# First full version of the layernorm and graph-attention layer: four hand-synchronised phases, with softmax weights factored into two masked matmuls per head

A Trainium2 kernel in raw Bass, reviewed for correctness before it was run.

## The reference

~~~python
import numpy as np
import jax
import jax.numpy as jnp
def _softmax(x, axis=-1):
    return jax.nn.softmax(x, axis=axis)
def _gelu(x):
    return jax.nn.gelu(x, approximate=True)
def _silu(x):
    return jax.nn.silu(x)
def _sigmoid(x):
    return jax.nn.sigmoid(x)
def _layernorm(x, axis=-1, eps=1e-5):
    m = jnp.mean(x, axis=axis, keepdims=True)
    v = jnp.var(x, axis=axis, keepdims=True)
    return (x - m) / jnp.sqrt(v + eps)
def _scatter_add(tgt, idx, src, axis=0):
    return tgt.at[idx].add(src)
def _segment_sum(src, seg, n):
    return jax.ops.segment_sum(src, seg, n)
kernel_name = 'mk_adj_preln_d1_adj_1024_094b8a'
def setup_inputs(seed: int = 0):
    np.random.seed(seed)
    _w = jnp.asarray
    def _rec_inputs():
        import jax
        import jax.numpy as jnp
        _gk = jax.random.key(seed)
        x = -0.0002928 + 1 * jax.random.normal(jax.random.fold_in(_gk, 1), (4096, 1024), jnp.float32)
        _a = jax.random.bernoulli(jax.random.fold_in(_gk, 2), 0.00390625, (4096, 4096))
        _a = jnp.logical_or(_a, jnp.swapaxes(_a, -1, -2))
        _a = jnp.logical_or(_a, jnp.eye(4096, dtype=bool))
        _af = _a.astype(jnp.float32)
        adj = _af
        return x, adj
    x, adj = _rec_inputs()
    def _L0_gnn_setup():
        import jax, jax.numpy as jnp
        import numpy as np
        N = 4096
        D_IN = 1024
        H = 16
        DH = D_IN // H
        ALPHA = 0.2
        MASK_VAL = -65500.0
        key = jax.random.key(seed)
        ks = jax.random.split(key, 7)
        x = jax.random.normal(ks[0], (N, D_IN), dtype=jnp.float32)
        adj = jax.random.randint(ks[1], (N, N), 0, 2).astype(jnp.float32)
        s = 1.0 / np.sqrt(D_IN)
        W_seq = jax.random.normal(ks[2], (D_IN, D_IN), dtype=jnp.float32) * s
        a1 = jax.random.normal(ks[3], (DH,), dtype=jnp.float32) / np.sqrt(DH)
        a2 = jax.random.normal(ks[4], (DH,), dtype=jnp.float32) / np.sqrt(DH)
        W_out = jax.random.normal(ks[5], (D_IN, D_IN), dtype=jnp.float32) * s
        b_out = jax.random.normal(ks[6], (D_IN,), dtype=jnp.float32) * 0.01
        return {'x': x, 'adj': adj, 'W_seq': W_seq, 'a1': a1, 'a2': a2, 'W_out': W_out, 'b_out': b_out}
    _L0_gnn_all = _L0_gnn_setup()
    _L0_gnn_in = {k: v for k, v in _L0_gnn_all.items() if k in ('W_seq', 'a1', 'a2', 'W_out', 'b_out', )}
    del _L0_gnn_all
    return {
        "x": x,
        "adj": adj,
        "L0_gnn_W_seq": _L0_gnn_in["W_seq"],
        "L0_gnn_a1": _L0_gnn_in["a1"],
        "L0_gnn_a2": _L0_gnn_in["a2"],
        "L0_gnn_W_out": _L0_gnn_in["W_out"],
        "L0_gnn_b_out": _L0_gnn_in["b_out"],
    }
def reference(x, adj, L0_gnn_W_seq, L0_gnn_a1, L0_gnn_a2, L0_gnn_W_out, L0_gnn_b_out):
    import jax
    import jax.numpy as jnp
    def _L0_gnn_ref(x, adj, W_seq, a1, a2, W_out, b_out):
        import jax, jax.numpy as jnp
        import numpy as np
        N = 4096
        D_IN = 1024
        H = 16
        DH = D_IN // H
        ALPHA = 0.2
        MASK_VAL = -65500.0
        seq = (x @ W_seq).reshape(N, H, DH)
        score1 = jnp.einsum('nhd,d->hn', seq, a1)
        score2 = jnp.einsum('nhd,d->hn', seq, a2)
        scores = score1[:, :, None] + score2[:, None, :]
        scores = jax.nn.leaky_relu(scores, negative_slope=ALPHA)
        scores = scores + (1.0 - adj)[None, :, :] * MASK_VAL
        attn = jax.nn.softmax(scores, axis=-1)
        hidden = jnp.einsum('hij,jhd->ihd', attn, seq).reshape(N, D_IN)
        hidden = hidden @ W_out + b_out
        return jax.nn.elu(hidden)
    h = jnp.maximum(_layernorm(x, axis=-1), 0.0)
    x = x + _L0_gnn_ref(h, adj, L0_gnn_W_seq, L0_gnn_a1, L0_gnn_a2, L0_gnn_W_out, L0_gnn_b_out)
    return x
_drawn_inputs = setup_inputs
def setup_inputs(seed=0):
    import zlib
    import numpy as np
    out = dict(_drawn_inputs(seed))
    spreads = {}
    factors = {'L0_gnn_a1': 3.409, 'L0_gnn_b_out': 6.555}
    for name, (base, spread) in spreads.items():
        noise = np.random.default_rng([zlib.crc32(name.encode()), seed]).standard_normal(out[name].shape)
        drawn = base * np.exp(spread * noise) if base else spread * noise
        out[name] = jnp.asarray(drawn.astype(out[name].dtype))
    for name, factor in factors.items():
        out[name] = (out[name] * factor).astype(out[name].dtype)
    return out
~~~

## The kernel

A first version; none has passed the check yet.

The kernel computes layernorm, relu and the projection, transposes the adjacency into bytes that hold fp8 1.0 (0x38), and forms the two scores per head. Because `exp(leaky(a+b))` factors on each side of `a+b > 0`, each head needs only two 0/1 masks multiplied with pre-weighted values. The values are split into fp16 high and low parts to keep near-fp32 accuracy, and the row factors and the denominator are applied afterwards. A final phase does the output projection, elu and residual, with every engine ordered by explicit semaphores.

~~~python
from contextlib import ExitStack
import concourse.bass as bass
from concourse import mybir
F32 = mybir.dt.float32
F16 = mybir.dt.float16
BF16 = mybir.dt.bfloat16
F8 = mybir.dt.float8e4
U8 = mybir.dt.uint8
I8 = mybir.dt.int8
U32 = mybir.dt.uint32
ALU = mybir.AluOpType
ACT = mybir.ActivationFunctionType
AX_X = mybir.AxisListType.X
RMAX = bass.bass_isa.ReduceOp.max
P = 128
ALPHA = 0.2
EPS = 1e-5
ONE_F8 = 0x38
LO_SCALE = 4096.0
E_SCALE = 64.0
def build(nc, x, adj, w_seq, a1, a2, w_out, b_out, out):
    N, D = x.shape
    DH = a1.shape[0]
    H = D // DH
    T = N // P
    K = D // P
    BANK = 512
    NY = D // BANK
    Q = 4
    QJ = T // Q
    IG = 8
    GI = IG * P
    NG = T // IG
    J = 4
    C = T // J
    M1_SLOTS, M0_SLOTS = 4, 2
    DC = DH + 1
    NV = 4 * DC
    QT = T // NG
    PK = 5 * T
    ON_DVE = (0, 3, 4, 5, 6, 7)
    assert T % IG == 0 and QT * NG == T and NV <= BANK
    seq_d = nc.dram_tensor("seq_by_head", (H, P, T, DH), F32, kind="Internal").ap()
    pack_d = nc.dram_tensor("pack_by_head", (H, P, PK), F32, kind="Internal").ap()
    arow_d = nc.dram_tensor("a_by_head", (H, N), F32, kind="Internal").ap()
    hid_d = nc.dram_tensor("hidden", (N, D), F32, kind="Internal").ap()
    def tools(ctx):
        return (lambda name, shape, dt: ctx.enter_context(nc.sbuf_tensor(name, shape, dt)),
                lambda name, shape, dt: ctx.enter_context(nc.psum_tensor(name, shape, dt)),
                lambda name: ctx.enter_context(nc.semaphore(name)))
    def identity(pool, tile, zeroed, made):
        pool.memset(tile[:], 0.0).then_inc(zeroed, 1)
        pool.wait_ge(zeroed, 1)
        pool.affine_select(out=tile[:], in_=tile[:], compare_op=ALU.not_equal, fill=1.0, base=0,
                           pattern=[[-1, P]], channel_multiplier=1).then_inc(made, 1)
    def project(adjT, A, B):
        with ExitStack() as ctx:
            sb, ps, sem = tools(ctx)
            w = sb("w_seq_sb", [P, K, D], F32)
            x_in = sb("x_in", [P, D], F32)
            xn = sb("xn", [P, D], F32)
            hT = sb("hT", [P, 2, K, P], F32)
            seq = sb("seq", [P, H, DH], F32)
            prod = sb("prod", [P, H, DH], F32)
            adj_in = sb("adj_in", [P, Q, QJ * P], F32)
            ident = sb("ident", [P, P], F32)
            ident16 = sb("ident16", [P, P], BF16)
            a12 = sb("a12", [P, 2, DH], F32)
            stats = sb("stats", [P, 2, 6], F32)
            mv = sb("mv", [P, 2], F32)
            var = sb("var", [P, 1], F32)
            std = sb("std", [P, 1], F32)
            rstd = sb("rstd", [P, 1], F32)
            xT_ps = ps("xT_ps", [P, K, P], F32)
            y_ps = ps("y_ps", [P, 2, D], F32)
            adj_ps = ps("adj_ps", [P, 2, QJ, P], BF16)
            w_loaded = sem("w_loaded")
            a12_loaded = sem("a12_loaded")
            x_loaded = sem("x_loaded")
            adj_loaded = [sem(f"adj_loaded{q}") for q in range(Q)]
            adj_turned = sem("adj_turned")
            adj_bank_free = sem("adj_bank_free")
            zeroed, zeroed16 = sem("zeroed"), sem("zeroed16")
            ident_made = sem("ident_made")
            stats_made = sem("stats_made")
            stats_seen = sem("stats_seen")
            mv_made = sem("mv_made")
            var_made = sem("var_made")
            std_made = sem("std_made")
            rstd_made = sem("rstd_made")
            xn_made = sem("xn_made")
            xT_done = sem("xT_done")
            hT_made = sem("hT_made")
            y_done = sem("y_done")
            seq_made = sem("seq_made")
            seq_stored = sem("seq_stored")
            prod_made = sem("prod_made")
            score_made = sem("score_made")
            block = ctx.enter_context(nc.Block())
            @block.sync
            def _(sp):
                sp.dma_start(x_in[:], x[0:P, :]).then_inc(x_loaded, 16)
                sp.dma_start(w[:], w_seq.rearrange("(k p) n -> p k n", p=P)).then_inc(w_loaded, 16)
                sp.dma_start(a12[:, 0, :], a1.partition_broadcast(P)).then_inc(a12_loaded, 16)
                sp.dma_start(a12[:, 1, :], a2.partition_broadcast(P)).then_inc(a12_loaded, 16)
                with sp.Fori(0, T) as t:
                    for q in range(Q):
                        sp.wait_ge(adj_turned, Q * t + q + 1)
                        sp.dma_start(adj_in[:, q, :], adj[bass.ts(t, P), q * QJ * P:(q + 1) * QJ * P]
                                     ).then_inc(adj_loaded[q], 16)
                        if q == 1:
                            sp.wait_ge(xn_made, t + 1)
                            sp.dma_start(x_in[:], x[bass.ts((t + 1) % T, P), :]).then_inc(x_loaded, 16)
            @block.gpsimd
            def _(pool):
                identity(pool, ident, zeroed, ident_made)
                identity(pool, ident16, zeroed16, ident_made)
            @block.vector
            def _(dve):
                def norm(t):
                    dve.wait_ge(x_loaded, 16 * (t + 1))
                    for n in range(2):
                        dve.bn_stats(stats[:, n, :], x_in[:, n * D // 2:(n + 1) * D // 2]).then_inc(stats_made, 1)
                    dve.wait_ge(stats_made, 2 * (t + 1))
                    dve.sem_inc(stats_seen, 1)
                    dve.wait_ge(xn_made, t)
                    dve.sem_inc(stats_seen, 1)
                    dve.bn_aggr(mv[:], stats[:]).then_inc(mv_made, 1)
                    dve.wait_ge(mv_made, t + 1)
                    dve.tensor_scalar(var[:], mv[:, 1:2], EPS, None, ALU.add).then_inc(var_made, 1)
                    dve.wait_ge(std_made, t + 1)
                    dve.reciprocal(rstd[:], std[:]).then_inc(rstd_made, 1)
                    dve.wait_ge(rstd_made, t + 1)
                    dve.wait_ge(xT_done, 2 * t)
                    dve.tensor_scalar(xn[:], x_in[:], mv[:, 0:1], rstd[:], ALU.subtract, ALU.mult
                                      ).then_inc(xn_made, 1)
                dve.sem_inc(seq_made, 2)
                norm(0)
                dve.wait_ge(a12_loaded, 32)
                with dve.Fori(0, T // 2) as tp:
                    for s in range(2):
                        t = 2 * tp + s
                        norm(t + 1)
                        dve.wait_ge(y_done, t + 3)
                        dve.wait_ge(seq_stored, 16 * t)
                        dve.tensor_copy(seq[:].rearrange("p h d -> p (h d)"), y_ps[:, s, :]).then_inc(seq_made, 1)
                        dve.wait_ge(seq_made, t + 3)
                        for n, S in enumerate((A, B)):
                            dve.wait_ge(score_made, 2 * t + n)
                            dve.tensor_tensor(prod[:], seq[:],
                                              a12[:, n:n + 1, :].to_broadcast([P, H, DH]), ALU.mult
                                              ).then_inc(prod_made, 1)
                            dve.wait_ge(prod_made, 2 * t + n + 1)
                            dve.tensor_reduce(S[:, bass.ds(t, 1), :], prod[:], AX_X, ALU.add
                                              ).then_inc(score_made, 1)
            @block.scalar
            def _(act):
                def root(t):
                    act.wait_ge(var_made, t + 1)
                    act.activation(std[:], var[:], ACT.Sqrt).then_inc(std_made, 1)
                def take_h(t, s):
                    act.wait_ge(y_done, t + 1)
                    for n in range(2):
                        act.wait_ge(xT_done, 2 * t + n + 1)
                        act.activation(hT[:, s, n * K // 2:(n + 1) * K // 2, :],
                                       xT_ps[:, n * K // 2:(n + 1) * K // 2, :], ACT.Relu
                                       ).then_inc(hT_made, 1)
                def take_adj(t, q):
                    act.wait_ge(adj_turned, Q * (t + 1) + q + 1)
                    act.activation(adjT[:, q * QJ:(q + 1) * QJ, bass.ts(t, P)], adj_ps[:, q % 2, :, :],
                                   ACT.Copy, scale=float(ONE_F8)).then_inc(adj_bank_free, 1)
                act.sem_inc(adj_bank_free, 2)
                root(0)
                take_h(0, 0)
                with act.Fori(0, T // 2) as tp:
                    for s in range(2):
                        t = 2 * tp + s
                        root(t + 1)
                        take_adj(t, 0)
                        take_adj(t, 1)
                        take_h(t + 1, 1 - s)
                        take_adj(t, 2)
                        take_adj(t, 3)
                        act.wait_ge(seq_made, t + 3)
                        act.dma_start(seq_d[:, :, bass.ds(t, 1), :].rearrange("h p t d -> p h (t d)"), seq[:]
                                      ).then_inc(seq_stored, 16)
                act.wait_ge(seq_stored, 16 * T)
            @block.tensor
            def _(pe):
                def turn_x(t):
                    pe.wait_ge(xn_made, t + 1)
                    pe.wait_ge(hT_made, 2 * t)
                    for k in range(K):
                        i = pe.transpose(xT_ps[:, k, :], xn[:, k * P:(k + 1) * P], ident[:])
                        if k % (K // 2) == K // 2 - 1:
                            i.then_inc(xT_done, 1)
                def turn_adj(t, q):
                    pe.wait_ge(adj_loaded[q], 16 * (t + 1))
                    pe.wait_ge(adj_bank_free, Q * t + q + 1)
                    upper = adj_in[:, q, :].bitcast(BF16).rearrange("p (j c two) -> p j c two", j=QJ, two=2)
                    for j in range(QJ):
                        i = pe.transpose(adj_ps[:, q % 2, j, :], upper[:, j, :, 1], ident16[:])
                    i.then_inc(adj_turned, 1)
                pe.sem_inc(y_done, 2)
                pe.sem_inc(adj_turned, Q)
                pe.wait_ge(ident_made, 2)
                turn_x(0)
                pe.wait_ge(w_loaded, 16)
                with pe.Fori(0, T // 2) as tp:
                    for s in range(2):
                        t = 2 * tp + s
                        turn_adj(t, 0)
                        turn_adj(t, 1)
                        pe.wait_ge(seq_made, t + 1)
                        for k in range(K):
                            if k % (K // 2) == 0:
                                pe.wait_ge(hT_made, 2 * t + 2 * k // K + 1)
                            if k == K // 2:
                                turn_x(t + 1)
                            for n in range(NY):
                                i = pe.matmul(y_ps[:, s, n * BANK:(n + 1) * BANK], hT[:, s, k, :],
                                              w[:, k, n * BANK:(n + 1) * BANK], start=k == 0, stop=k == K - 1)
                        i.then_inc(y_done, 1)
                        turn_adj(t, 2)
                        turn_adj(t, 3)
    def factors(A, B):
        with ExitStack() as ctx:
            sb, ps, sem = tools(ctx)
            ident = sb("ident_f", [P, P], F32)
            top = sb("top", [P, H], F32)
            bmax = sb("bmax", [P, H], F32)
            diff = sb("diff", [P, H, T], F32)
            z = sb("z", [P, H, T], F32)
            zlo = sb("zlo", [P, H, T], F32)
            zhi = sb("zhi", [P, H, T], F32)
            e = sb("e", [P, 2, H, T], F32)
            pack = sb("pack", [P, H, PK], F32)
            aT = sb("aT", [H, N], F32)
            aT_ps = ps("aT_ps", [P, 2, BANK], F32)
            zeroed, ident_made = sem("zeroed_f"), sem("ident_made_f")
            top_made, bmax_made = sem("top_made"), sem("bmax_made")
            args_made = sem("args_made")
            e_made, pack_made = sem("e_made"), sem("pack_made")
            aT_done, aT_taken = sem("aT_done"), sem("aT_taken")
            stored = sem("factors_stored")
            block = ctx.enter_context(nc.Block())
            @block.gpsimd
            def _(pool):
                identity(pool, ident, zeroed, ident_made)
                pool.wait_ge(top_made, 1)
                pool.partition_all_reduce(bmax[:], top[:], P, RMAX).then_inc(bmax_made, 1)
            @block.vector
            def _(dve):
                def heads_first(S):
                    return S[:].rearrange("p t h -> p h t")
                dve.tensor_reduce(top[:], heads_first(B), AX_X, ALU.max).then_inc(top_made, 1)
                dve.tensor_scalar(pack[:, :, 0:T], heads_first(B), -1.0, None, ALU.mult).then_inc(pack_made, 1)
                dve.wait_ge(bmax_made, 1)
                wide = bmax[:].unsqueeze(2).to_broadcast([P, H, T])
                dve.tensor_tensor(diff[:], heads_first(B), wide, ALU.subtract).then_inc(args_made, 1)
                dve.tensor_tensor(z[:], heads_first(A), wide, ALU.add).then_inc(args_made, 1)
                dve.wait_ge(args_made, 2)
                dve.tensor_scalar(zlo[:], z[:], 0.0, 1.0 - ALPHA, ALU.min, ALU.mult).then_inc(args_made, 1)
                dve.tensor_scalar(zhi[:], z[:], 0.0, ALPHA - 1.0, ALU.max, ALU.mult).then_inc(args_made, 1)
                dve.wait_ge(e_made, 2)
                for n in range(2):
                    dve.tensor_scalar(pack[:, :, (n + 1) * T:(n + 2) * T], e[:, n, :, :], E_SCALE * LO_SCALE,
                                      None, ALU.mult).then_inc(pack_made, 1)
            @block.tensor
            def _(pe):
                pe.wait_ge(ident_made, 1)
                for g in range(T // 4):
                    if g >= 2:
                        pe.wait_ge(aT_taken, g - 1)
                    for n in range(4):
                        i = pe.transpose(aT_ps[0:H, g % 2, n * P:(n + 1) * P], A[:, 4 * g + n, :], ident[:])
                    i.then_inc(aT_done, 1)
            @block.scalar
            def _(act):
                for g in range(T // 4):
                    act.wait_ge(aT_done, g + 1)
                    act.activation(aT[:, g * BANK:(g + 1) * BANK], aT_ps[0:H, g % 2, :], ACT.Copy
                                   ).then_inc(aT_taken, 1)
                act.wait_ge(args_made, 4)
                act.activation(e[:, 0], diff[:], ACT.Exp).then_inc(e_made, 1)
                act.activation(e[:, 1], diff[:], ACT.Exp, scale=ALPHA).then_inc(e_made, 1)
                F = pack[:, :, 3 * T:5 * T].rearrange("p h (t two) -> p h t two", two=2)
                act.activation(F[:, :, :, 0], zlo[:], ACT.Exp).then_inc(pack_made, 1)
                act.activation(F[:, :, :, 1], zhi[:], ACT.Exp).then_inc(pack_made, 1)
            @block.sync
            def _(sp):
                sp.wait_ge(aT_taken, T // 4)
                sp.dma_start(arow_d, aT[:]).then_inc(stored, 16)
                sp.wait_ge(pack_made, 5)
                sp.dma_start(pack_d.rearrange("h p c -> p h c"), pack[:]).then_inc(stored, 16)
                sp.wait_ge(stored, 32)
    def attend(adjT):
        with ExitStack() as ctx:
            sb, ps, sem = tools(ctx)
            arow = sb("arow", [P, 2, GI], F32)
            m1 = sb("m1", [P, M1_SLOTS, J, GI], F8)
            m0 = sb("m0", [P, M0_SLOTS, J, GI], F8)
            vals = sb("vals", [P, 2, T, 2, 2, DC], F16)
            pack = sb("pack_h", [P, 2, PK], F32)
            seq1 = sb("seq1", [P, QT, DC], F32)
            prod = sb("prod_v", [P, 2, QT, DC], F32)
            lo_part = sb("lo_part", [P, 2, 2, 2, DC], F32)
            side = sb("side", [P, IG, 2, DC], F32)
            both, hid = side[:, :, 0, :], side[:, :, 1, 0:DH]
            rden = sb("rden", [P, IG, 1], F32)
            acc = ps("acc", [P, IG, BANK], F32)
            pack_loaded = [sem(f"pack_loaded{n}") for n in range(2)]
            seq_loaded = sem("seq_loaded")
            arow_loaded = [sem(f"arow_loaded{n}") for n in range(2)]
            ones_made = sem("ones_made")
            prod_made = sem("prod_v_made")
            hi_made = sem("hi_made")
            vals_made = sem("vals_made")
            above_act = sem("above_act")
            above_dve = sem("above_dve")
            m1_made = sem("m1_made")
            m0_made = sem("m0_made")
            masks_used = sem("masks_used")
            waits_passed = sem("waits_passed")
            acc_done = sem("acc_done")
            lo_taken = sem("lo_taken")
            acc_free = sem("acc_free")
            sides_scaled = sem("sides_scaled")
            both_made = sem("both_made")
            rden_made = sem("rden_made")
            hid_made = sem("hid_made")
            hid_stored = sem("hid_stored")
            block = ctx.enter_context(nc.Block())
            def head(hp, s, ahead):
                return (2 * hp + s + ahead) % H
            @block.sync
            def _(sp):
                def load_seq(h, q):
                    sp.dma_start(seq1[:, :, 0:DH], seq_d[bass.ds(h, 1), :, q * QT:(q + 1) * QT, :]
                                 .rearrange("h p t d -> (h p) t d")).then_inc(seq_loaded, 16)
                def load_pack(h, slot):
                    sp.dma_start(pack[:, slot, :], pack_d[bass.ds(h, 1), :, :].rearrange("h p c -> (h p) c")
                                 ).then_inc(pack_loaded[slot], 16)
                def load_arow(h, g, slot):
                    sp.dma_start(arow[:, slot, :], arow_d[bass.ds(h, 1), g * GI:(g + 1) * GI]
                                 .rearrange("h n -> (h n)").partition_broadcast(P)).then_inc(arow_loaded[slot], 16)
                load_pack(0, 0)
                load_arow(0, 0, 0)
                for q in range(NG):
                    if q:
                        sp.wait_ge(prod_made, 2 * q)
                    load_seq(0, q)
                with sp.Fori(0, H // 2) as hp:
                    for s in range(2):
                        for g in range(NG):
                            n = (2 * hp + s) * NG + g
                            if g == 0:
                                sp.wait_ge(hid_made, n)
                                load_pack(head(hp, s, 1), 1 - s)
                            sp.wait_ge(m1_made, C * n)
                            load_arow(head(hp, s, (g + 1) // NG), (g + 1) % NG, (g + 1) % 2)
                            sp.wait_ge(prod_made, 2 * (n + NG))
                            load_seq(head(hp, s, 1), g)
                            sp.wait_ge(hid_made, n + 1)
                            sp.dma_start(hid_d[g * GI:(g + 1) * GI, :]
                                         .rearrange("(t p) c -> p t c", p=P)[:, :, bass.ts(2 * hp + s, DH)],
                                         hid).then_inc(hid_stored, 16)
                sp.wait_ge(hid_stored, 16 * H * NG)
                for slot in range(2):
                    sp.wait_ge(pack_loaded[slot], 16 * (H // 2 + 1 - slot))
                    sp.wait_ge(arow_loaded[slot], 16 * (H * NG // 2 + 1 - slot))
            @block.scalar
            def _(act):
                def compare(hp, s, g, c):
                    hs, gs = (s + (g // NG)) % 2, g % NG
                    grp = (2 * hp + s) * NG + g
                    n = grp * C + c
                    act.wait_ge(masks_used, n + 1)
                    if c == 0:
                        act.wait_ge(arow_loaded[gs % 2], 16 * ((2 * hp + s) * (NG // 2) + g // 2 + 1))
                    for j in range(J - (c in ON_DVE)):
                        i = act.activation(m1[:, c % M1_SLOTS, j, :].bitcast(I8), arow[:, gs % 2, :], ACT.Sign,
                                           bias=pack[:, hs, c * J + j:c * J + j + 1], scale=-1.0)
                    i.then_inc(above_act, 1)
                def hi(q, slot, qq, e):
                    act.wait_ge(prod_made, 2 * q + e + 1)
                    act.activation(vals[:, slot, qq * QT:(qq + 1) * QT, e, 0, :], prod[:, e, :, :], ACT.Copy,
                                   scale=1.0 / LO_SCALE).then_inc(hi_made, 1)
                act.wait_ge(pack_loaded[0], 16)
                act.sem_inc(acc_free, 4)
                for q in range(NG):
                    for e in range(2):
                        hi(q, 0, q, e)
                for c in range(C // 2):
                    compare(0, 0, 0, c)
                with act.Fori(0, H // 2) as hp:
                    for s in range(2):
                        for g in range(NG):
                            n = (2 * hp + s) * NG + g
                            for c in range(C // 2, C):
                                compare(hp, s, g, c)
                                if c in (C // 2 + 1, C // 2 + 2):
                                    if g == 0 and c == C // 2 + 1:
                                        act.wait_ge(masks_used, M1_SLOTS + C * n)
                                    hi(n + NG, 1 - s, g, c - C // 2 - 1)
                            if g == NG - 1:
                                act.wait_ge(pack_loaded[1 - s], 16 * (hp + 1 + s))
                            compare(hp, s, g + 1, 0)
                            compare(hp, s, g + 1, 1)
                            for p in range(IG // 2):
                                if p < IG // 2 - 1:
                                    act.wait_ge(acc_done, 3 * n + p + 1)
                                else:
                                    act.wait_ge(masks_used, M1_SLOTS + C * (n + 1))
                                act.wait_ge(acc_free, 4 * n + p + 3)
                                acc4 = acc[:, 2 * p:2 * p + 2, 0:NV].rearrange("p b (m x d) -> p b m x d", m=2, x=2)
                                act.activation(lo_part[:, p % 2], acc4[:, :, :, 1, :], ACT.Copy,
                                               scale=1.0 / LO_SCALE).then_inc(lo_taken, 1)
                            compare(hp, s, g + 1, 2)
                            compare(hp, s, g + 1, 3)
            @block.vector
            def _(dve):
                def compare(hp, s, g, c):
                    hs, gs = (s + (g // NG)) % 2, g % NG
                    n = ((2 * hp + s) * NG + g) * C + c
                    dve.wait_ge(masks_used, n + 1)
                    dve.wait_ge(arow_loaded[gs % 2], 16 * ((2 * hp + s) * (NG // 2) + g // 2 + 1))
                    dve.tensor_scalar(m1[:, c % M1_SLOTS, J - 1, :].bitcast(U8), arow[:, gs % 2, :],
                                      pack[:, hs, c * J + J - 1:c * J + J], 255.0, ALU.is_gt, ALU.mult
                                      ).then_inc(above_dve, 1)
                def adj_bits(g, c):
                    return adjT[:, c * J:(c + 1) * J, (g % NG) * GI:(g % NG + 1) * GI].bitcast(U32)
                def mask1(hp, s, g, c):
                    grp = (2 * hp + s) * NG + g
                    n = grp * C + c
                    if c in ON_DVE:
                        compare(hp, s, g, c)
                        dve.wait_ge(above_dve, grp * len(ON_DVE) + ON_DVE.index(c) + 1)
                    dve.wait_ge(above_act, n + 1)
                    m = m1[:, c % M1_SLOTS].bitcast(U32)
                    dve.tensor_tensor(m, m, adj_bits(g, c), ALU.bitwise_and).then_inc(m1_made, 1)
                def mask0(hp, s, g, c):
                    n = ((2 * hp + s) * NG + g) * C + c
                    dve.wait_ge(m1_made, n + 1)
                    dve.wait_ge(masks_used, n + 1 + M1_SLOTS - M0_SLOTS)
                    dve.tensor_tensor(m0[:, c % M0_SLOTS].bitcast(U32), m1[:, c % M1_SLOTS].bitcast(U32),
                                      adj_bits(g, c), ALU.bitwise_xor).then_inc(m0_made, 1)
                def prepare(q, slot, qq, e):
                    E = pack[:, slot, (e + 1) * T + qq * QT:(e + 1) * T + (qq + 1) * QT]
                    dve.wait_ge(seq_loaded, 16 * (q + 1))
                    if not isinstance(q, int) or q:
                        dve.wait_ge(vals_made, 2 * q + e - 1)
                    dve.tensor_tensor(prod[:, e], seq1[:], E.unsqueeze(2).to_broadcast([P, QT, DC]), ALU.mult
                                      ).then_inc(prod_made, 1)
                def lo(q, slot, qq, e):
                    v = vals[:, slot, qq * QT:(qq + 1) * QT, e]
                    dve.wait_ge(prod_made, 2 * q + e + 1)
                    dve.wait_ge(hi_made, 2 * q + e + 1)
                    dve.scalar_tensor_tensor(v[:, :, 1, :], v[:, :, 0, :], -LO_SCALE, prod[:, e], ALU.mult, ALU.add
                                             ).then_inc(vals_made, 1)
                def take(n, p):
                    acc4 = acc[:, 2 * p:2 * p + 2, 0:NV].rearrange("p b (m x d) -> p b m x d", m=2, x=2)
                    dve.wait_ge(lo_taken, 4 * n + p + 1)
                    dve.tensor_tensor(side[:, 2 * p:2 * p + 2], lo_part[:, p % 2], acc4[:, :, :, 0, :], ALU.add
                                      ).then_inc(acc_free, 1)
                dve.memset(seq1[:, :, DH:DC], 1.0).then_inc(ones_made, 1)
                dve.wait_ge(ones_made, 1)
                dve.wait_ge(pack_loaded[0], 16)
                for q in range(NG):
                    for e in range(2):
                        prepare(q, 0, q, e)
                    for e in range(2):
                        lo(q, 0, q, e)
                for c in range(C // 2):
                    mask1(0, 0, 0, c)
                    if c < M0_SLOTS:
                        mask0(0, 0, 0, c)
                for c in range(M0_SLOTS, C // 2):
                    mask0(0, 0, 0, c)
                with dve.Fori(0, H // 2) as hp:
                    for s in range(2):
                        for g in range(NG):
                            n = (2 * hp + s) * NG + g
                            if g == 0:
                                dve.wait_ge(pack_loaded[1 - s], 16 * (hp + 1 + s))
                            for k, c in enumerate(range(C // 2, C)):
                                mask1(hp, s, g, c)
                                if k == 0:
                                    prepare(n + NG, 1 - s, g, 0)
                                if k == 1:
                                    prepare(n + NG, 1 - s, g, 1)
                                mask0(hp, s, g, c)
                                if k == 2:
                                    lo(n + NG, 1 - s, g, 0)
                                if k == 3:
                                    lo(n + NG, 1 - s, g, 1)
                            mask1(hp, s, g + 1, 0)
                            mask0(hp, s, g + 1, 0)
                            mask1(hp, s, g + 1, 1)
                            dve.wait_ge(hid_stored, 16 * n)
                            for p in range(IG // 2):
                                take(n, p)
                            mask0(hp, s, g + 1, 1)
                            F = pack[:, s, 3 * T + 2 * IG * g:3 * T + 2 * IG * (g + 1)]
                            dve.wait_ge(acc_free, 4 * n + 8)
                            side_m = side[:].rearrange("p b m d -> p (b m) d")
                            dve.tensor_tensor(side_m, side_m, F.unsqueeze(2).to_broadcast([P, 2 * IG, DC]),
                                              ALU.mult).then_inc(sides_scaled, 1)
                            mask1(hp, s, g + 1, 2)
                            dve.wait_ge(sides_scaled, n + 1)
                            dve.tensor_tensor(both, side[:, :, 0, :], side[:, :, 1, :], ALU.add
                                              ).then_inc(both_made, 1)
                            mask0(hp, s, g + 1, 2)
                            dve.wait_ge(both_made, n + 1)
                            dve.reciprocal(rden[:], both[:, :, DH:DC]).then_inc(rden_made, 1)
                            mask1(hp, s, g + 1, 3)
                            dve.wait_ge(rden_made, n + 1)
                            dve.tensor_tensor(hid, both[:, :, 0:DH], rden[:].to_broadcast([P, IG, DH]), ALU.mult
                                              ).then_inc(hid_made, 1)
                            mask0(hp, s, g + 1, 3)
            @block.tensor
            def _(pe):
                pe.sem_inc(masks_used, M1_SLOTS)
                with pe.Fori(0, H // 2) as hp:
                    for s in range(2):
                        with pe.Fori(0, NG) as g:
                            n = (2 * hp + s) * NG + g
                            pe.wait_ge(vals_made, 2 * NG * (2 * hp + s + 1))
                            for c in range(C):
                                pe.wait_ge(m0_made, C * n + c + 1)
                                pe.sem_inc(waits_passed, 1)
                                for j in range(J):
                                    v = vals[:, s, c * J + j].rearrange("p m x d -> p m (x d)")
                                    first, last = c == 0 and j == 0, c == C - 1 and j == J - 1
                                    for t in range(IG):
                                        if first and t % 2 == 0:
                                            pe.wait_ge(acc_free, 4 * n + t // 2 + 1)
                                            pe.sem_inc(waits_passed, 1)
                                        for m, mask in enumerate((m1, m0)):
                                            slot = c % (M0_SLOTS if m else M1_SLOTS)
                                            i = pe.matmul(acc[:, t, m * 2 * DC:(m + 1) * 2 * DC],
                                                          mask[:, slot, j, t * P:(t + 1) * P], v[:, m, :],
                                                          start=first and m == 0, stop=last and m == 1,
                                                          skip_group_check=True)
                                        if last and t % 2 == 1 and t < IG - 1:
                                            i.then_inc(acc_done, 1)
                                i.then_inc(masks_used, 1)
                pe.wait_ge(masks_used, M1_SLOTS + C * NG * H)
                pe.sem_inc(masks_used, C // 2)
    def output():
        with ExitStack() as ctx:
            sb, ps, sem = tools(ctx)
            w = sb("w_out_sb", [P, K, D], F32)
            h_in = sb("h_in", [P, 2, D], F32)
            x_in = sb("x_in_o", [P, 2, D], F32)
            bias = sb("bias", [P, D], F32)
            ident = sb("ident_o", [P, P], F32)
            hT = sb("hT_o", [P, 2, K, P], F32)
            y = sb("y", [P, D], F32)
            low = sb("low", [P, D], F32)
            ex = sb("ex", [P, 2, D], F32)
            high = sb("high", [P, D], F32)
            res = sb("res", [P, 2, D], F32)
            hT_ps = ps("hT_ps", [P, K, P], F32)
            y_ps = ps("y_ps_o", [P, 2, D], F32)
            w_loaded, bias_loaded = sem("w_out_loaded"), sem("bias_loaded")
            h_loaded = [sem(f"h_loaded{n}") for n in range(2)]
            x_loaded = [sem(f"x_loaded_o{n}") for n in range(2)]
            zeroed, ident_made = sem("zeroed_o"), sem("ident_made_o")
            turned = sem("turned")
            hT_made = sem("hT_made_o")
            y_done = sem("y_done_o")
            y_taken = sem("y_taken")
            low_made, ex_made, high_made = sem("low_made"), sem("ex_made"), sem("high_made")
            res_made = sem("res_made")
            out_stored = [sem(f"out_stored{n}") for n in range(2)]
            block = ctx.enter_context(nc.Block())
            @block.sync
            def _(sp):
                def load_h(t, s):
                    sp.wait_ge(turned, 2 * t + 2)
                    sp.dma_start(h_in[:, s, :], hid_d[bass.ts(t % T, P), :]).then_inc(h_loaded[s], 16)
                load_h(0, 0)
                sp.dma_start(w[:], w_out.rearrange("(k p) n -> p k n", p=P)).then_inc(w_loaded, 16)
                sp.dma_start(bias[:], b_out.partition_broadcast(P)).then_inc(bias_loaded, 16)
                with sp.Fori(0, T // 2) as tp:
                    for s in range(2):
                        t = 2 * tp + s
                        load_h(t + 1, 1 - s)
                        sp.wait_ge(res_made, t + 1)
                        sp.dma_start(x_in[:, s, :], x[bass.ts(t, P), :]).then_inc(x_loaded[s], 16)
            @block.gpsimd
            def _(pool):
                identity(pool, ident, zeroed, ident_made)
            @block.tensor
            def _(pe):
                def turn(t, s):
                    pe.wait_ge(h_loaded[s], 16 * (t // 2 + 1))
                    pe.wait_ge(hT_made, 2 * t)
                    for k in range(K):
                        i = pe.transpose(hT_ps[:, k, :], h_in[:, s, k * P:(k + 1) * P], ident[:])
                        if k % (K // 2) == K // 2 - 1:
                            i.then_inc(turned, 1)
                pe.sem_inc(turned, 4)
                pe.sem_inc(y_done, 2)
                pe.wait_ge(ident_made, 1)
                turn(0, 0)
                pe.wait_ge(w_loaded, 16)
                with pe.Fori(0, T // 2) as tp:
                    for s in range(2):
                        t = 2 * tp + s
                        pe.wait_ge(y_taken, t + 1)
                        for k in range(K):
                            if k % (K // 2) == 0:
                                pe.wait_ge(hT_made, 2 * t + 2 * k // K + 1)
                            if k == K // 2:
                                turn(t + 1, 1 - s)
                            for n in range(NY):
                                i = pe.matmul(y_ps[:, s, n * BANK:(n + 1) * BANK], hT[:, s, k, :],
                                              w[:, k, n * BANK:(n + 1) * BANK], start=k == 0, stop=k == K - 1)
                        i.then_inc(y_done, 1)
            @block.scalar
            def _(act):
                def take_h(t, s):
                    act.wait_ge(y_done, t + 1)
                    for n in range(2):
                        act.wait_ge(turned, 2 * t + n + 5)
                        act.activation(hT[:, s, n * K // 2:(n + 1) * K // 2, :],
                                       hT_ps[:, n * K // 2:(n + 1) * K // 2, :], ACT.Copy).then_inc(hT_made, 1)
                take_h(0, 0)
                with act.Fori(0, T // 2) as tp:
                    for s in range(2):
                        t = 2 * tp + s
                        take_h(t + 1, 1 - s)
                        act.wait_ge(low_made, t + 1)
                        act.activation(ex[:, s, :], low[:], ACT.Exp).then_inc(ex_made, 1)
                        act.wait_ge(res_made, t + 3)
                        act.dma_start(out[bass.ts(t, P), :], res[:, s, :]).then_inc(out_stored[s], 16)
                for n in range(2):
                    act.wait_ge(out_stored[n], 16 * T // 2)
            @block.vector
            def _(dve):
                dve.sem_inc(y_taken, 2)
                dve.sem_inc(res_made, 2)
                dve.wait_ge(bias_loaded, 16)
                with dve.Fori(0, T // 2) as tp:
                    for s in range(2):
                        t = 2 * tp + s
                        dve.wait_ge(y_done, t + 3)
                        dve.tensor_tensor(y[:], y_ps[:, s, :], bias[:], ALU.add).then_inc(y_taken, 1)
                        dve.wait_ge(y_taken, t + 3)
                        dve.tensor_scalar(low[:], y[:], 0.0, None, ALU.min).then_inc(low_made, 1)
                        dve.wait_ge(x_loaded[s], 16 * (tp + 1))
                        dve.wait_ge(res_made, t + 2)
                        dve.scalar_tensor_tensor(high[:], y[:], 0.0, x_in[:, s, :], ALU.max, ALU.add
                                                 ).then_inc(high_made, 1)
                        dve.wait_ge(ex_made, t + 1)
                        dve.wait_ge(high_made, t + 1)
                        dve.wait_ge(out_stored[s], 16 * tp)
                        dve.scalar_tensor_tensor(res[:, s, :], ex[:, s, :], -1.0, high[:], ALU.add, ALU.add
                                                 ).then_inc(res_made, 1)
    with ExitStack() as ctx:
        adjT = ctx.enter_context(nc.sbuf_tensor("adjT", [P, T, N], U8))
        with ExitStack() as inner:
            A = inner.enter_context(nc.sbuf_tensor("A", [P, T, H], F32))
            B = inner.enter_context(nc.sbuf_tensor("B", [P, T, H], F32))
            project(adjT, A, B)
            factors(A, B)
        attend(adjT)
    output()
_INS = ["x", "adj", "L0_gnn_W_seq", "L0_gnn_a1", "L0_gnn_a2", "L0_gnn_W_out", "L0_gnn_b_out"]
def kernel(**inputs):
    import numpy as _np
    import concourse.bacc as _bacc
    from concourse import mybir as _mybir
    from concourse.bass_utils import run_bass_kernel_spmd as _run
    nc = _bacc.Bacc("TRN2", target_bir_lowering=False, num_devices=1)
    arrays, args = {}, []
    for name in _INS:
        a = _np.ascontiguousarray(inputs[name])
        arrays[f"in_{name}"] = a
        args.append(nc.dram_tensor(f"in_{name}", a.shape, _mybir.dt.from_np(a.dtype), kind="ExternalInput").ap())
    out = nc.dram_tensor("out_0", inputs["x"].shape, _mybir.dt.float32, kind="ExternalOutput").ap()
    build(nc, *args, out)
    r = _run(nc, [arrays], core_ids=[0])
    return r.results[0]["out_0"]
~~~

## The check

The check is the build for the chip, then a run in the instruction-level simulator with its race detector on. The run must end, and the outputs must be finite and agree with the reference within bounds. The ways it can end:

A. it passes
B. a data race: two accesses to the same memory (SBUF, PSUM or DRAM) that nothing orders, a PSUM bank conflict among them
C. a semaphore race: a wait that different increments can meet, or an increment or clear that is not ordered with a wait and can change what the wait sees
D. deadlock or hang: instructions wait on each other for ever, whether the build finds the cycle, the simulator stops, or the run times out
E. NaN or inf turns up in an output or on the way
F. wrong values: finite, but they differ from the reference by more than the check allows
G. a read of memory that was never written or still holds another tile's data, or an access out of bounds
H. the build refuses the kernel: no space, an operand or instruction that the hardware rules do not allow, or a check of the builder such as low-precision accumulation
I. the chip stops the program with an error

## The review, before the run

**Space.** `attend` needs 131072 B for `adjT` plus about 79840 B, or 210912 B. `project` needs about 210400 B. The Trainium skill's SBUF page gives about 208 KiB usable (212992 B), so both fit, with some 2 KiB to spare. PSUM is exactly full in `project` (2+4+2 banks) and in `attend` (8 banks).

**project.**
- `adj_turned` starts at 4, so `Q * t + q + 1` on sync means `turn_adj(t-1, q)` has finished.
- `adj_bank_free` starts at 2, so a transpose waits for the copy two steps back, which used the same bank.
- `y_done` and `seq_made` start at 2 and give the two-tile distance for `hT` and `y_ps`.
- `norm(T)`, `turn_x(T)` and `take_h(T)` run once past the end. They are fed by T+1 x loads, so all counts balance.
- `mv`, `stats`, `std`, `rstd` and `prod` each have a wait before reuse.
- `turn_x(t+1)` inside an accumulation writes other banks.

**factors.** `pack_made` reaches 1+2+2 = 5 from two engines, and its only wait is for the total. With z = a+bmax, the factors `exp(0.8*min(z,0))` and `exp(-0.8*max(z,0))` match subtraction of `leaky(z)`. Every exponent is at most 0.

**attend, masks.**
- Mask index n waits `masks_used >= n+1`. With 4 precharged, this means mask n-4 is consumed, the same `m1` slot.
- `m0` waits n+3, so mask n-2 is consumed.
- Sign(-(a+b)) gives 0xFF, 0x00 or 0x01. AND with 0x38 keeps only the positives, and XOR with the adjacency yields the rest.
- ACT writes three or four j slices and DVE writes the fourth where `c in ON_DVE`, so no byte is left unwritten.
- `above_dve` uses `grp * 6 + index + 1`, in DVE program order.

**attend, accumulators.**
- `start=first and m == 0` clears the written-bits of the whole bank. The first `m0` matmul then overwrites columns 130–259, and later ones add. This agrees with the skill's PSUM page.
- `acc_free` gets 4 from ACT and then DVE increments. Those follow `lo_taken`, which follows the ACT increment, so the two sources are ordered.
- PE for group n, pair p waits `4n+p+1`, which is `take(n-1,p)`.
- `lo_part` waits `4n+p+3`, which is the take two steps back.
- ACT and DVE never read one bank together, because `take` waits `lo_taken`.

**attend, loads and values.**
- `arow` has one semaphore per slot. A reload waits `m1_made >= 8n`, which covers both comparing engines.
- A `pack` reload waits `hid_made >= n`.
- `seq1` reloads wait `prod_made >= 2(n+4)`.
- `vals` of the next head is written only after `masks_used >= 4+8n` at g = 0.
- `side` waits `hid_stored >= 16n`.

**attend, tail.** Group 64's masks wait for at most 518. PE ends at 516, waits there and adds 4. The final sync waits match the load counts (9 and 8 for `pack`, 33 and 32 for `arow`).

**Deadlock.** In iteration n, DVE's `mask0(n+1,0)` needs mask (n,6). The takes need only group n. `mask0(n+1,1)` needs (n,7), and `mask0(n+1,2)` needs (n+1,0), which the takes release. ACT's `hi` waits on a `prepare` that DVE issues earlier. No cycle was found.

**output.** `turned` starts at 4 and `y_taken` and `res_made` at 2, which are correct two-tile distances. `low`, `ex`, `high` and `res` are each protected. Elu is `max(y,0) + exp(min(y,0)) - 1`.

**Numerics.** Hi is about 64·e·seq and lo is at most a few hundred, both well inside fp16. Self-loops keep the denominator positive.

**Least trusted.**
- `load_arow` merges `"h n -> (h n)"` with h of size 1 and stride 4096 over a 1024-long slice. It builds only if the merge ignores unit dimensions.
- The fp8 mask against fp16 values relies on mixed operand dtypes being accepted.
- `above_act` is raised only by the last activation of a group, so it relies on ACT finishing in order, which the skill's PSUM page supports with its strict-FIFO queue.
- ACT's `hi` and DVE's `lo` write interleaved but disjoint bytes of `vals`.
- The phase boundaries rely on the block's closing barrier covering unfinished engine work.

Chances: A 56, B 10, C 5, D 5, E 1, F 4, G 2, H 16, I 1.

Forecast: A

## The result

The version passed the check.

## Why

The one run shown is a pass. The reasons below come from reading the code. No earlier try and no run with a part left out is printed, so every "slip" is not run.

**Mask slots.** Mask i of the whole run waits `masks_used >= i + 1`, and PE first adds `M1_SLOTS` (4). Mask i-4 is therefore consumed before its `m1` slot is rewritten. For `m0` the wait is i+3, so mask i-2 is consumed. A constant one lower would let ACT (in `m1`) or DVE (in `m0`) overwrite a mask that PE still reads.

**The ACT and DVE interlock.** After the eight masks of group n, ACT does compares 0 and 1 of group n+1, then the four `lo_part` copies, then compares 2 and 3. Copy p waits `acc_free >= 4 * n + p + 3`, so copy p = 2 needs DVE's first `take`. DVE does `mask1` 0, `mask0` 0 and `mask1` 1 before the takes. Of ACT's work for group n+1 those need only compares 0 and 1, which precede ACT's copies; what they need of PE belongs to group n.

If `mask1(hp, s, g + 1, 2)` stood before the takes, DVE would wait for compare 2 behind ACT's copies, while copy 2 waited for a take behind DVE's mask: a deadlock. Likewise `mask0` of chunk 2 needs chunk 0 of group n+1 consumed. PE starts that chunk after the first take and cannot finish it before the last, so this call must follow them, as it does.

**PSUM.** `start=first and m == 0` clears the written-bits of the whole bank once. The first `m0` matmul finds columns 130–259 clear and overwrites, and later matmuls add. A start on both m values would clear the bits of the first group, whose next matmul would replace its sum; the Trainium skill's PSUM page describes this rule. Before it reuses a bank pair, PE waits for the `take` of that pair from the previous group. `take` waits `lo_taken`, so ACT has finished with the pair as well.

**Values.** `prepare` of step q waits `vals_made >= 2 * q + e - 1`, which is `lo` of step q-1 for the same e, so `prod[:, e]` is free. ACT's `hi` has read it too, because `lo` waits `hi_made`. The extra ACT wait `M1_SLOTS + C * n` before the next head's values is already implied: compare c = 5 just before it waits 8n+6, above 8n+4.

**Tail.** The look-ahead builds four masks of a group that does not exist, with indices 512–515. Their `mask0` waits reach 518, while PE ends at 4 + 8·64 = 516. `pe.sem_inc(masks_used, C // 2)` lifts it to 520. Without that line DVE would stop at wait 517.

**Numbers.** On ACT's slices a neighbour with a+b > 0 gives Sign -1, hence byte 0xFF; on DVE's slices `is_gt` times 255 is meant to give the same byte. AND with 0x38 leaves the fp8 code of 1.0, and the other signs leave 0. XOR with the adjacency gives the complement among neighbours. `zlo` and `zhi` turn the two exponentials into `leaky(a+b) - leaky(a+bmax)` in both cases, and no exponent is positive.

**Not settled.** The pass gives no error margin, so it does not show how much the low fp16 half contributes. It shows that the builder takes fp8 masks with fp16 values and the `"h n -> (h n)"` merge, but not by which rule. Why `waits_passed` and `stats_seen` are incremented, though nothing waits on them, is not shown.

## On a chip

No chip run is shown. A chip would still have to confirm the accuracy of `Exp` and `Sqrt`, whose table budgets the skill's ScalarE page gives as 400 and 65536 ULP, and that `Sign` written as int8 yields the bytes 0xFF, 0x00 and 0x01, on which the masks rest by the code.

## The review in hindsight

The forecast was right. What decided it was counting semaphores with real numbers: 4 precharged credits for the mask slots, the tail's 518 against 516 plus 4, and the two-tile offsets in the first and last phases. The suspicion about the `arow` merge was fair and stayed open because no printed line of the code could close it.

There is one real gap. The deadlock paragraph says "The takes need only group n", which holds for PE, and names only ACT's `hi` as a tie between ACT and DVE. It leaves out that ACT's third `lo_part` copy waits for DVE's first `take`, and that this take stands behind `mask1(hp, s, g + 1, 1)`, which waits for ACT's compare 1. The cycle is avoided because ACT issues compares 0 and 1 before that third copy. Setting the two engines' bodies side by side shows this.

The numerics line is also thin. It bounds the high and low halves from above, and gives only self-loops for the denominator.

## What to carry to other kernels

Where two engines feed each other through small rings, write both loop bodies side by side and check that each wait is met by something the other engine can reach without passing a wait that depends on work standing behind the first wait. Where a loop builds work ahead, count the last look-ahead's waits against the final semaphore value and find the line that pays the difference. Where two accumulation groups are open at once in the same PSUM bank and 32-partition quadrant, check that only the first matmul issued there clears the written-bits (or, on trn2, that the region was memset to 0 and none does) and that the columns are disjoint.
